# A change to a kernel

A Trainium2 kernel in raw Bass. Each change is traced through the code before it is run; then its result is given, and at the end why.

## The inputs

From the reference program:

~~~python
kernel_name = 'mk_seq_preln_d1_jaxref_r4_775e1c'
~~~

The reference program's inputs, by name, type and shape:

~~~text
L0_attn_x: float32 [16, 512, 256]
L0_attn_alpha: float32 []
L0_attn_Wq: float32 [256, 256]
L0_attn_bq: float32 [256]
L0_attn_Wk: float32 [256, 256]
L0_attn_bk: float32 [256]
L0_attn_Wv: float32 [256, 256]
L0_attn_bv: float32 [256]
L0_attn_W_o: float32 [16, 16, 16]
L0_attn_Wfc: float32 [256, 256]
L0_attn_bfc: float32 [256]
L0_ffn_W1: float32 [8, 256, 512]
L0_ffn_b1: float32 [8, 512]
L0_ffn_W3: float32 [8, 256, 512]
L0_ffn_b3: float32 [8, 512]
L0_ffn_W2: float32 [8, 512, 256]
L0_ffn_b2: float32 [8, 256]
L0_ffn_Wg: float32 [256, 8]
L0_ffn_bg: float32 [8]
L0_ffn_Wf: float32 [256, 256]
L0_ffn_bf: float32 [256]
~~~

## The kernel

This version passes the check below. Parts that the changes do not touch are left out, as marked.

~~~python
import numpy as np
import concourse.bass as bass
from concourse import mybir
from contextlib import ExitStack
F32 = mybir.dt.float32
F16 = mybir.dt.float16
BF16 = mybir.dt.bfloat16
I32 = mybir.dt.int32
U32 = mybir.dt.uint32
U16 = mybir.dt.uint16
ALU = mybir.AluOpType
ACT = mybir.ActivationFunctionType
AX = mybir.AxisListType
P = 128
B, S, D, H, HD = 16, 512, 256, 16, 16
MAX_W, MIN_W = 120, 24
HALF_MAX = MAX_W // 2
NT = S // P
NC = D // P
PAIRS = H // 2
Q = 64
NK = S // Q
ROUNDS = 2 * NK
# ... lines 24 to 27 left out
NE, HID, TOPK = 8, 512, 2
# ... lines 29 to 33 left out
META = 8
M_TOKEN, M_GATES, M_FIRST = 0, 2, 6
ROW = 2 * D + META
# ... lines 37 to 47 left out
N_MATS, MAT = 3, NC * HID
# ... lines 49 to 52 left out
def exists(b):
    return 0 <= b < B
def wait(eng, sem, value):
    if value <= 0:
        return
    eng.wait_ge(sem, value)
def wait_on_tick(nc, pool, tick, column, sem, value):
    if isinstance(value, int) and value <= 0:
        return
    pool.wait_ge(sem, value)
    nc.gpsimd.tensor_tensor(tick[:, column:column + 1], tick[:, NB:NB + 1], tick[:, NB:NB + 1], ALU.add)
LEAD_BATCHES = 2
FIRST_STEP, LAST_STEP = -1, B + 2
JOB_SLOTS = {0: ("V", 1, 0), 1: ("V", 1, 1), 2: ("T", 3, 0), 3: ("T", 3, 1), 4: ("D", -1, 0), 5: ("D", -1, 1), 6: ("QK", 3, 0),
             7: ("R", -2, 0), 9: ("QK", 3, 1), 10: ("G", -1, 0), 11: ("G", -1, 1), 12: ("QK", 3, 2), 13: ("M", 1, 0),
             14: ("G", -1, 2), 15: ("QK", 3, 3)}
def shared_bank_jobs():
# ... lines 70 to 73 left out
    for i in range(FIRST_STEP, LAST_STEP + 1):
        for n in sorted(JOB_SLOTS):
            stage, ahead, k = JOB_SLOTS[n]
# ... lines 77 to 97 left out
def loaded_expert(i):
    return (i + 1) // 2 if i % 2 and 0 <= (i + 1) // 2 < NE else None
def split_expert(i):
    return i // 2 if i % 2 == 0 and 0 <= i // 2 < NE else None
def stored_expert(i):
    return (i - 1) // 2 if i % 2 and 0 <= (i - 1) // 2 < NE else None
# ... lines 104 to 107 left out
def build_setup(nc, io, keep):
    with ExitStack() as ctx:
        def sb(name, shape, dt=F32):
            return ctx.enter_context(nc.sbuf_tensor(name, shape, dt))
        def sem(name):
            return ctx.enter_context(nc.semaphore(name))
# ... lines 114 to 142 left out
        s_w2 = [sem(f"s_w2in{p}") for p in range(2)]
        s_w2f = [sem(f"s_w2fst{p}") for p in range(2)]
        s_b2c = sem("s_b2c")
        s_b2, s_b2a, s_b2p, s_id, s_wt, s_wtc, s_wf, s_wfc, s_wcc, s_bias = (
            sem(n) for n in ("s_b2", "s_b2a", "s_b2p", "s_id", "s_wt", "s_wtc", "s_wfp", "s_wfc", "s_wcc", "s_bias"))
        s_ld, s_wo, s_wz, s_mag, s_all, s_iota, s_exp, s_exped, s_wc, s_flu = (
            sem(n) for n in ("s_ld", "s_wo", "s_wz", "s_mag", "s_all", "s_iota", "s_exp", "s_exped", "s_wc", "s_flu"))
# ... lines 150 to 152 left out
        def _(sp):
# ... lines 154 to 163 left out
            for n, dst in (("bfc", keep["bfc_row"]), ("bf", keep["bf_row"])):
                sp.dma_start(dst[:], io[n].rearrange("(a n) -> a n", a=1).to_broadcast([P, D])).then_inc(s_ld, 16)
            sp.dma_start(keep["bg_row"][:], io["bg"].rearrange("(a n) -> a n", a=1).to_broadcast([P, 8])).then_inc(s_ld, 16)
            sp.dma_start(keep["wg"][:], io["Wg"].rearrange("(c p) n -> p c n", p=P)).then_inc(s_ld, 16)
            sp.dma_start(last2[:], io["x"][:, S - 2:S, :]).then_inc(s_ld, 16)
            sp.dma_start(alpha[:], io["alpha"].to_broadcast([P, 1])).then_inc(s_ld, 16)
            for k in range(2):
                sp.dma_start(first2[:, k:k + 1], io["x"][0:1, S - 2 + k, 0:1].to_broadcast([P, 1])).then_inc(s_ld, 16)
# ... lines 172 to 174 left out
            for h in range(H):
                p0, e, half, seg = HD * (h % PAIRS), h % 2, h // 2 % 2, h // 4 % 2
# ... lines 177 to 182 left out
        def _(pool):
# ... lines 184 to 207 left out
            nc.gpsimd.partition_all_reduce(fluct_all[:], fluct[:], P, bass.bass_isa.ReduceOp.add).then_inc(s_all, 1)
        @block.scalar
        def _(act):
# ... lines 211 to 217 left out
            def copy_transposed(e):
                act.wait_ge(s_wt, e + 1)
                nc.scalar.activation(w2_t[e % 2][:], p_w2t[:, e % 2], ACT.Copy).then_inc(s_wtc, 1)
# ... lines 221 to 223 left out
            for e in range(NE):
# ... lines 225 to 229 left out
                nc.scalar.activation(w2f[e % 2][:], p_w2f[:, e % 2], ACT.Copy).then_inc(s_wfc, 1)
# ... lines 231 to 279 left out
        def _(dve):
# ... lines 281 to 287 left out
            nc.vector.memset(keep["fill_rows"][:, :, 2 * D:2 * D + 2].bitcast(I32), NOWHERE)
            dve.wait_ge(s_b2, 48)
            nc.vector.tensor_copy(b2_all[:], b2_t[:, :, :, None].to_broadcast([P, NC, NE, P])).then_inc(s_b2a, 1)
            for p in range(2):
                nc.vector.memset(keep["v"][p][:], 1.0)
            nc.vector.memset(keep["ks"][0][:], M_SCALE)
            dve.wait_ge(s_ld, LOADS)
            dve.drain()
            for k, n in enumerate(("q", "k", "v")):
                nc.vector.tensor_reduce(out=mag[:, k:k + 1], in_=w_in[n][:], axis=AX.XY, op=ALU.max, apply_absolute_value=True)
            for k in range(2):
                last = nc.vector.tensor_reduce(out=mag[:, M_BQ + k:M_BQ + k + 1], in_=b_cols[:, NC * k:NC * k + NC],
                                               axis=AX.X, op=ALU.max, apply_absolute_value=True)
            for k in range(2):
                last = nc.vector.tensor_reduce(out=mag[:, M_EB + NE * k:M_EB + NE * k + NE], in_=keep["b13"][:, k], axis=AX.X, op=ALU.max,
# ... lines 303 to 306 left out
            nc.vector.tensor_tensor(last2[:, 0, :], last2[:, 1, :], last2[:, 0, :], ALU.subtract)
            nc.vector.tensor_copy(sg[:, 0:1], alpha[:])
            nc.vector.tensor_tensor(first2[:, 0:1], first2[:, 1:2], first2[:, 0:1], ALU.subtract)
            dve.drain()
            nc.vector.tensor_reduce(out=fluct[0:B, :], in_=last2[:, 0, :], axis=AX.X, op=ALU.add,
                                    apply_absolute_value=True).then_inc(s_flu, 1)
            nc.vector.tensor_reduce(out=first2[:, 1:2], in_=first2[:, 0:1], axis=AX.X, op=ALU.max,
# ... lines 314 to 317 left out
            nc.vector.tensor_scalar(dist[Q:P, :], dist[Q:P, :], float(Q), None, ALU.add)
            nc.vector.tensor_copy(bv_wide[:], bv_cols[:, :, None].to_broadcast([P, NC, P]))
# ... lines 320 to 325 left out
            nc.vector.tensor_scalar(sg[:, 2:3], sg[:, 1:2], 1.0, None, ALU.add)
# ... lines 327 to 329 left out
            nc.vector.tensor_scalar(sg[:, 3:4], fluct_all[:], 1.0 / (B * D), None, ALU.mult)
            dve.drain()
            nc.vector.tensor_tensor(sg[:, 3:4], sg[:, 3:4], first2[:, 1:2], ALU.subtract)
            dve.drain()
            nc.vector.scalar_tensor_tensor(sg[:, 4:5], sg[:, 3:4], sg[:, 2:3], first2[:, 1:2], ALU.mult, ALU.add).then_inc(s_exp, 1)
# ... lines 335 to 337 left out
            for k in range(2):
                nc.vector.scalar_tensor_tensor(mag_all[:, M_BQ + k:M_BQ + k + 1], mag_all[:, M_WQ + k:M_WQ + k + 1], float(D),
                                               mag_all[:, M_BQ + k:M_BQ + k + 1], ALU.mult, ALU.add)
# ... lines 341 to 357 left out
            nc.vector.scalar_tensor_tensor(keep["unscale"][:, 3:4], mag_pow[:, M_BQ:M_BQ + 1], 1.0 / float(np.sqrt(HD)),
                                           mag_pow[:, M_BK:M_BK + 1], ALU.mult, ALU.mult)
            for k, n in enumerate(("q", "k", "v")):
                nc.vector.tensor_scalar(keep[f"w{n}_hi"][:], w_in[n][:], mag_inv[:, k:k + 1], None, ALU.mult)
            dve.drain()
            for k, n in enumerate(("q", "k", "v")):
                nc.vector.scalar_tensor_tensor(keep[f"w{n}_lo"][:], w_in[n][:], mag_inv[:, k:k + 1], keep[f"w{n}_hi"][:],
                                               ALU.mult, ALU.subtract)
            dve.wait_ge(s_exped, 2)
            nc.vector.tensor_scalar(sg[:, 6:7], sg[:, 5:6], 1.0, None, ALU.add)
# ... lines 368 to 370 left out
            nc.vector.tensor_scalar(sg[:, 7:8], sg[:, 6:7], float(MAX_W - MIN_W), float(MIN_W), ALU.mult, ALU.add)
# ... lines 372 to 376 left out
            nc.vector.tensor_tensor(keep["bfc_row"][:], p_w2t[:, 1, 1, 0:D], keep["bfc_row"][:], ALU.add)
            dve.drain()
def build_attention(nc, io, keep):
    with ExitStack() as ctx:
        def sb(name, shape, dt=F32):
            return ctx.enter_context(nc.sbuf_tensor(name, shape, dt))
        def pb(name, shape, dt=F32):
            return ctx.enter_context(nc.psum_tensor(name, shape, dt))
        def sem(name):
            return ctx.enter_context(nc.semaphore(name))
        xt = [sb(f"xt{p}", [P, NT, D]) for p in range(2)]
        xn = sb("xn", [P, NT, D])
# ... lines 389 to 395 stand in the diff
        qk_hi = sb("qk_hi", [P, 4, S], F16)
        qk_lo = sb("qk_lo", [P, 4, S], F16)
        probs = [sb(f"probs{p}", [P, 4, WIN]) for p in range(3)]
        out_t = sb("out_t", [P, 2, S])
        att_t = sb("att_t", [P, S])
# ... lines 401 to 403 left out
        m_rows = sb("m_rows", [Q, P], F16)
# ... lines 405 to 409 left out
        mv2 = sb("mv2", [P, NT, 2])
        rs2, var2 = sb("rs2", [P, NT]), sb("var2", [P, NT])
        lg, ge, gates = sb("lg", [P, NT, NE]), sb("ge", [P, NT, NE]), sb("gates", [P, NT, NE])
        gm, gs = sb("gm", [P, NT]), sb("gs", [P, NT])
        gw = [sb(f"gw{j}", [P, NT]) for j in range(TOPK)]
# ... lines 415 to 421 stand in the diff
        unscale = keep["unscale"]
        cnt_i, cnt_f = sb("cnt_i", [P, NE], I32), sb("cnt_f", [P, NE])
        first_f, fill_f = sb("first_f", [P, NE + 1]), sb("fill_f", [P, NE])
        mags, w_pow = sb("mags", [P, NE, N_MATS]), sb("w_pow", [P, NE, N_MATS])
        bound = sb("bound", [P, 2, NE])
        s_tab, s_mags, s_fill = sem("s_tab"), sem("s_mags"), sem("s_fill_first")
        w_mat = sb("w_mat", [P, N_MATS, MAT])
        w_hi, w_lo = sb("w_hi", [P, N_MATS, MAT], F16), sb("w_lo", [P, N_MATS, MAT], F16)
        w_sum = sb("w_sum", [P, N_MATS])
        w_mag, w_all, w_inv = sb("w_mag", [P, N_MATS]), sb("w_all", [P, N_MATS]), sb("w_inv", [P, N_MATS])
        w_rows = sb("w_rows", [P, P, N_MATS])
        s_magw, s_magr, s_wsum = sem("s_magw"), sem("s_magr"), sem("s_wsum")
        s_wld, s_wmag, s_wall, s_winv, s_whi, s_wlo, s_wst = (
            sem(n) for n in ("s_wld", "s_wmag", "s_wall", "s_winv", "s_whi", "s_wlo", "s_wst"))
# ... lines 436 to 438 left out
        p_sh = pb("p_sh", [P, 2, 512])
        mag_dram = nc.dram_tensor("mag_dram", [NE, P, N_MATS], F32, kind="Internal").ap()
        qk_dram = nc.dram_tensor("qk_dram", [2, 2, 2, D, S], F16, kind="Internal").ap()
        s_x = [sem(f"s_x{p}") for p in range(2)]
        s_xres = sem("s_xres")
# ... lines 444 to 450 stand in the diff
        s_full = [sem(f"s_full{p}") for p in range(2)]
        s_free = [sem(f"s_free{p}") for p in range(2)]
        s_xh, s_qk = sem("s_xh"), sem("s_qk")
        s_sc, s_mx = sem("s_sc"), sem("s_mx")
        s_st, s_pr, s_pv = sem("s_st"), sem("s_pr"), sem("s_pv")
        s_placed = sem("s_placed")
        s_att, s_res, s_hi2, s_lo2 = sem("s_att"), sem("s_res"), sem("s_hi2"), sem("s_lo2")
        s_taken = sem("s_taken")
        block = ctx.enter_context(nc.Block())
        STACK_DMAS = 12
        MROW_DMAS = 4
        HALF = PAIRS // 2
# ... lines 463 to 468 stand in the diff
            def load_residual(b):
                taken(sp, s_free, "D", b - 1, 1)
                sp.dma_start(x_res[:], io["x"][b].rearrange("(t p) d -> p t d", p=P)).then_inc(s_xres, 16)
            def stage(b, w):
# ... lines 473 to 493 stand in the diff
                    p0 = Q * e + 3 * HD
                    for half in range(2):
                        sp.dma_start(qs[b % 2][p0:p0 + 1, HALF * half:HALF * half + HALF, :].rearrange("a g (k q) -> a (g k) q", q=Q),
                                     m_rows[Q // 2 * e:Q // 2 * e + Q // 2, Q * half:Q * half + Q]).then_inc(s_mrow, 16)
            def store(b):
                sp.wait_ge(s_xo, b + 1)
                sp.dma_start(io["out"][b].rearrange("(t p) d -> p t d", p=P), x2[:]).then_inc(s_x2st, 16)
            load_x(0)
            load_x(1)
            for b in range(LEAD_BATCHES):
                stage(b, 0)
# ... lines 505 to 530 stand in the diff
                        sp.dma_start(keep["w_first"][part][:], io["w_split"][0, part].rearrange("p (k c) -> p k c", k=N_MATS)).then_inc(s_mags, 16)
                    sp.dma_start(mags[:], io["w_mags"].rearrange("e p k -> p e k")).then_inc(s_mags, 16)
            sp.wait_ge(s_tab, 1)
            fill(nc, sp, io, keep, 0, s_fill)
            sp.wait_ge(s_x2st, 16 * B)
            sp.wait_ge(s_fill, 16)
        @block.gpsimd
        def _(pool):
            def rstd(var, rs):
                return nc.gpsimd.tensor_tensor(rs[:], var[:], keep["neg_half"][:], ALU.pow)
            def norm(b):
                pool.wait_ge(s_mv1, b + 1)
                wait(pool, s_xn, b)
                rstd(var1, rs1)
                pool.drain()
                nc.gpsimd.tensor_tensor(shift1[:], less1[:], rs1[:], ALU.mult).then_inc(s_rs1, 1)
            def split_qk(b, k):
                taken(pool, s_free, "QK", b, k)
# ... lines 549 to 555 stand in the diff
                nc.gpsimd.tensor_copy(words[:, :, M_TOKEN:M_TOKEN + 2].bitcast(I32)[:, :, 0], keep["token"][:])
                nc.gpsimd.tensor_copy(gate_words[:, :, 0], gw[0][:])
                nc.gpsimd.tensor_copy(gate_words[:, :, 1], gw[1][:])
                nc.gpsimd.tensor_copy(words[:, :, M_FIRST:M_FIRST + 2].bitcast(F32)[:, :, 0], first[0][:])
                pool.drain()
                for t in range(1, NT):
                    nc.gpsimd.tensor_tensor(runs[:, t + 1, :], runs[:, t, :], ranks[:, 1, t, :], ALU.add)
                    pool.drain()
                nc.gpsimd.tensor_tensor(pos[:], ranks[:, 0], runs[:, 0:NT, :], ALU.add)
                pool.drain()
                nc.gpsimd.tensor_copy(runs[:, 0, :], runs[:, NT, :])
                nc.gpsimd.tensor_tensor(pos[:], pos[:], keep["region_row"][:, None, :].to_broadcast([P, NT, NE]), ALU.add)
                nc.gpsimd.tensor_scalar(keep["token"][:], keep["token"][:], float(S), 0.0, ALU.add, ALU.add)
                pool.drain()
                for j in range(TOPK):
                    nc.gpsimd.tensor_tensor(pick2[:], one[j][:], pos[:], ALU.mult)
                    pool.drain()
                    for half in (4, 2):
                        nc.gpsimd.tensor_tensor(pick2[:, :, 0:half], pick2[:, :, 0:half], pick2[:, :, half:2 * half], ALU.add)
# ... lines 575 to 596 stand in the diff
            def second_norm(b):
                pool.wait_ge(s_mv2, b + 1)
# ... lines 599 to 605 stand in the diff
                    split_qk(b, k)
            norm(2)
            for i in STEPS:
                if exists(i + 2) and i > FIRST_STEP:
# ... lines 610 to 623 stand in the diff
                    second_norm(i - 1)
                if exists(i - 2):
                    place(i - 2)
                if exists(i):
# ... lines 628 to 640 stand in the diff
                act.wait_ge(s_rs1, b + 1)
                filled(act, s_full, "T", b - 1, 1)
                for t in range(NT):
                    last = nc.scalar.activation(xn[:, t, :], xt[b % 2][:, t, :], ACT.Identity, bias=shift1[:, t:t + 1], scale=rs1[:, t:t + 1])
                last.then_inc(s_xn, 1)
            def transposed_hi(b, c):
# ... lines 647 to 650 left out
                nc.scalar.activation(xh[b % 2][:, c, :], p_sh[:, bank, :], ACT.Copy).then_inc(s_xh, 1)
            def scaled_qk(b, k):
                bank, _, full = job("QK", b, k)
                wait(act, s_qk, 4 * b + k - 3)
                wait(act, s_stage[k // 2], 32 * b)
# ... lines 656 to 660 left out
            def scaled_values(b, k):
                if k == 0:
                    wait(act, s_pv, ROUNDS * (b - 2))
                bank, _, full = job("V", b, k)
                act.wait_ge(s_full[bank], full)
                nc.scalar.activation(v[b % 3][:, 4 * k:4 * k + 4, :, 0:HD].rearrange("p j u d -> p (j u) d"),
                                     p_sh[:, bank, :].rearrange("p (n d) -> p n d", d=HD), ACT.Copy, scale=unscale[:, 2:3]).then_inc(s_free[bank], 1)
            def exps(b, n):
                r = ROUNDS * b + n
                lo, hi, _ = window(n % NK)
                act.wait_ge(s_st, r + 1)
                wait(act, s_pv, r - 2)
# ... lines 673 to 675 left out
            def maxima(b):
                bank, _, full = job("M", b, 0)
                act.wait_ge(s_full[bank], full)
                wait(act, s_mrow, 16 * MROW_DMAS * b)
                nc.scalar.activation(m_rows[:], p_sh[0:Q, bank, 0:P], ACT.Copy, scale=-1.0 / M_SCALE).then_inc(s_free[bank], 1)
            def gate_operand(b, c):
                bank, _, full = job("G", b, c)
                act.wait_ge(s_full[bank], full)
# ... lines 684 to 691 stand in the diff
                if k < 2:
                    act.dma_start(w_mat[:, k, :].rearrange("p (c h) -> p c h", c=NC),
                                  io[("W1", "W3")[k]][e].rearrange("(c p) h -> p c h", p=P)).then_inc(s_wld, 16)
                else:
                    act.dma_start(w_mat[:, k, :], io["w2f"][e]).then_inc(s_wld, 16)
            def spread_magnitudes(e, k):
# ... lines 698 to 700 left out
                else:
                    act.wait_ge(s_magw, 16 * e + 16)
                    wait(act, s_wsum, e)
                    act.dma_start(w_rows[:], mag_dram[e].rearrange("(a q) k -> a q k", a=1).to_broadcast([P, P, N_MATS])).then_inc(s_magr, 16)
            def squares(e, k):
                if k == 0:
                    act.wait_ge(s_wld, 48 * e + 48)
                    wait(act, s_wst, 48 * e)
                nc.scalar.activation(w_hi[:, k, :], w_mat[:, k, :], ACT.Square, accum_out=w_mag[:, k:k + 1]).then_inc(s_wmag, 1)
            def scaled_weights(e, k):
# ... lines 711 to 713 left out
                nc.scalar.activation(w_mat[:, k, :], w_mat[:, k, :], ACT.Copy, scale=w_inv[:, k:k + 1])
                act.drain()
                nc.scalar.activation(w_hi[:, k, :], w_mat[:, k, :], ACT.Copy).then_inc(s_whi, 1)
            def copy_ranks(b):
                bank, _, full = job("R", b, 0)
                act.wait_ge(s_full[bank], full)
                wait(act, s_placed, b)
                nc.scalar.activation(ranks[:].rearrange("p a t e -> p (a t e)"), p_sh[:, bank, 0:2 * NT * NE], ACT.Copy).then_inc(s_free[bank], 1)
# ... lines 722 to 724 left out
            for b in range(LEAD_BATCHES):
                norm(b)
# ... lines 727 to 730 left out
            for i in STEPS:
                for n in range(ROUNDS):
                    if exists(i):
                        exps(i, n)
                    if exists(i + 3) and n == 0:
                        norm(i + 3)
                    if exists(i + 1):
# ... lines 738 to 741 left out
                    if exists(i + 3):
# ... lines 743 to 746 left out
                    if exists(i - 2):
                        if n == 1:
                            gate_exp(i - 2)
                        if n == 7:
                            copy_ranks(i - 2)
                    if exists(i - 1):
                        if n in (10, 11):
                            gate_operand(i - 1, n - 10)
# ... lines 755 to 763 stand in the diff
                        if n in (0, 2):
                            spread_magnitudes(split_expert(i), n // 2)
                        if n in (10, 13, 14):
                            scaled_weights(split_expert(i), (10, 13, 14).index(n))
        @block.vector
        def _(dve):
            def over_experts(x):
                return x[:, :, None].to_broadcast([P, NT, NE])
# ... lines 772 to 774 left out
            def stats(st, mv, var, s_mv):
# ... lines 776 to 779 left out
                nc.vector.tensor_scalar(var[:], mv[:, :, 1], EPS, X_SCALE ** -2, ALU.add, ALU.mult).then_inc(s_mv, 1)
            def normalise(dst, x, mv, rs):
                for t in range(NT):
                    last = nc.vector.tensor_scalar(dst[:, t, :], x[:, t, :], mv[:, t, 0:1], rs[:, t:t + 1], ALU.subtract, ALU.mult)
                return last
            def first_stats(b):
# ... lines 786 to 789 left out
                wait(dve, s_rs1, b)
                nc.vector.tensor_scalar(less1[:], mv1[:, :, 0], -1.0, None, ALU.mult)
                nc.vector.tensor_scalar(var1[:], mv1[:, :, 1], EPS, X_SCALE ** -2, ALU.add, ALU.mult).then_inc(s_mv1, 1)
# ... lines 793 to 795 left out
            def transposed_lo(b, c):
                bank, _, _ = job("T", b, c)
                dve.wait_ge(s_xh, 2 * b + c + 1)
                nc.vector.tensor_tensor(xl[b % 2][:, c, :], p_sh[:, bank, :], xh[b % 2][:, c, :],
                                        ALU.subtract).then_inc(s_free[bank], 1)
            def magnitudes(e):
                dve.wait_ge(s_magr, 16 * e + 16)
                nc.vector.tensor_reduce(out=w_sum[:], in_=w_rows[:].rearrange("p q k -> p k q"), axis=AX.X, op=ALU.max).then_inc(s_wsum, 1)
            def weight_scales(e):
                dve.wait_ge(s_wall, e + 1)
                nc.vector.tensor_scalar(w_inv[:], w_all[:], W_TINY, None, ALU.max)
# ... lines 807 to 812 left out
            def row_max(r):
                b, gk, k = r // ROUNDS, r % ROUNDS // NK, r % NK
                lo, hi, _ = window(k)
                if r % ROUNDS == 0:
                    filled(dve, s_full, "M", b - 2, 0)
                dve.wait_ge(s_sc, r + 1)
                maxes = mx[:, b % 2, 0:Q].rearrange("p (e s k) -> p e s k", e=2, k=NK)[:, :, 2 * gk:2 * gk + 2, k]
                nc.vector.tensor_reduce(out=maxes, in_=p_max[:, :, 0:2 * WIN].rearrange("p e (s w) -> p e s w", s=2)[:, :, :, 0:hi - lo],
                                        axis=AX.X, op=ALU.max).then_inc(s_mx, 1)
            def take_out(b, gk):
                if gk == 0:
                    filled(dve, s_full, "D", b - 1, 1)
                dve.wait_ge(s_pv, ROUNDS * b + NK * gk + NK)
                for half in range(2):
                    nc.vector.transpose(out_t[:, half, :], p_out[:, half, :]).then_inc(s_taken, 1)
            def divide(b, gk):
                dve.drain()
                blocks = out_t[:].rearrange("p h (c r) -> p h c r", r=32)
                nc.vector.reciprocal(sums[:], blocks[:, :, :, HD])
                dve.drain()
                nc.vector.tensor_tensor(att_t[:].rearrange("p (c h d) -> p h c d", h=2, d=HD), blocks[:, :, :, 0:HD],
                                        sums[:, :, :, None].to_broadcast([P, 2, S // 32, HD]), ALU.mult)
                dve.drain()
                nc.vector.transpose(att[:, gk, :], att_t[:]).then_inc(s_att, 1)
            def residual(b, k):
                if k == 0:
                    dve.wait_ge(s_res, b + 1)
                    wait(dve, s_x2st, 16 * b)
                bank, _, full = job("D", b, k)
                dve.wait_ge(s_full[bank], full)
                nc.vector.tensor_tensor(x2[:, 2 * k:2 * k + 2, :], p_sh[:, bank, :].rearrange("p (t d) -> p t d", t=2),
                                        x_res[:, 2 * k:2 * k + 2, :], ALU.add).then_inc(s_free[bank], 1)
            def second_norm(b):
                dve.wait_ge(s_rs2, b + 1)
# ... lines 847 to 852 stand in the diff
                nc.vector.scalar_tensor_tensor(lg[:], p_sh[:, bank, 0:NT * NE].rearrange("p (t e) -> p t e", t=NT), 1.0 / X_SCALE,
                                               keep["bg_row"][:, None, :].to_broadcast([P, NT, NE]), ALU.mult, ALU.add).then_inc(s_free[bank], 1)
                dve.drain()
                nc.vector.tensor_reduce(out=gm[:], in_=lg[:], axis=AX.X, op=ALU.max)
                dve.drain()
                nc.vector.tensor_tensor(lg[:], lg[:], over_experts(gm), ALU.subtract).then_inc(s_lg, 1)
            def softmax_gates(b):
                dve.wait_ge(s_ge, b + 1)
                nc.vector.tensor_reduce(out=gs[:], in_=ge[:], axis=AX.X, op=ALU.add)
# ... lines 862 to 865 left out
            def choose(b, j):
                dve.drain()
                if j == 0:
                    wait(dve, s_placed, b)
                nc.vector.tensor_reduce(out=gw[j][:], in_=gates[:], axis=AX.X, op=ALU.max)
# ... lines 871 to 873 left out
                nc.vector.tensor_tensor(pick[:], one[j][:], keep["expert_row"][:, None, :].to_broadcast([P, NT, NE]), ALU.mult)
                dve.drain()
                nc.vector.tensor_reduce(out=first[j][:], in_=pick[:], axis=AX.X, op=ALU.max)
# ... lines 877 to 879 left out
                if j == 0:
                    nc.vector.scalar_tensor_tensor(gates[:], one[0][:], -2.0, gates[:], ALU.mult, ALU.add)
                else:
                    nc.vector.tensor_tensor(chosen[:], one[0][:], one[1][:], ALU.add).then_inc(s_ch, 1)
            def expert_tables():
                dve.wait_ge(s_placed, B)
                table = keep["table"]
                counts = keep["runs"][:, 0, :]
                nc.vector.tensor_scalar(cnt_i[:], counts, float(FT - 1), None, ALU.add)
                nc.vector.memset(first_f[:], 0.0)
                nc.vector.scalar_tensor_tensor(fill_f[:], keep["expert_row"][:], float(REGION), counts, ALU.mult, ALU.add)
                dve.drain()
                nc.vector.tensor_scalar(cnt_i[:], cnt_i[:], FT.bit_length() - 1, None, ALU.logical_shift_right)
                nc.vector.tensor_scalar(table[:, T_FILL, :], fill_f[:], -float(REGION), None, ALU.add)
# ... lines 894 to 897 left out
                for e in range(NE):
                    nc.vector.tensor_tensor(first_f[:, e + 1:e + 2], first_f[:, e:e + 1], cnt_f[:, e:e + 1], ALU.add)
                    dve.drain()
                nc.vector.tensor_copy(table[:, T_FIRST, :], first_f[:, 0:NE]).then_inc(s_tab, 1)
            def expert_scales():
# ... lines 903 to 906 left out
                for k in range(2):
                    nc.vector.scalar_tensor_tensor(bound[:, k, :], mags[:, :, k], BOUND, keep["b_mag"][:, k, :], ALU.mult, ALU.add)
# ... lines 909 to 928 left out
            for i in STEPS:
                for n in range(ROUNDS):
                    r = max_round(i, n)
                    if r is not None:
                        row_max(r)
                    if exists(i + 3):
                        if n in (3, 4):
                            transposed_lo(i + 3, n - 3)
                    if exists(i - 2):
# ... lines 938 to 941 left out
                    if exists(i - 1):
# ... lines 943 to 948 left out
                        if n == 7:
                            dve.drain()
                            part_stats(x2, st2, range(NT))
                            stats(st2, mv2, var2, s_mv2)
                    if exists(i):
                        if n == 9:
                            take_out(i, 0)
                        if n == 10:
                            divide(i, 0)
# ... lines 958 to 963 stand in the diff
                        if n == 5:
                            magnitudes(split_expert(i))
                        if n == 8:
                            weight_scales(split_expert(i))
                    if exists(i + 4):
# ... lines 969 to 976 left out
        def _(pe):
            def shared(stage, b, k):
                bank, free, _ = job(stage, b, k)
                wait(pe, s_free[bank], free)
                return bank
            def transposes(stage, b, c, src, ready):
                bank = shared(stage, b, c)
                if c == 0:
                    pe.wait_ge(ready, b + 1)
                for t in range(NT):
                    last = nc.tensor.transpose(p_sh[:, bank, P * t:P * t + P], src[:, t, P * c:P * c + P], keep["ident"][:])
                last.then_inc(s_full[bank], 1)
            def project(b, k):
# ... lines 990 to 995 left out
                for j, (w, x) in enumerate(terms):
# ... lines 997 to 1000 left out
            def values(b, k):
                terms = [(xh, keep["wv_hi"]), (xh, keep["wv_lo"]), (xl, keep["wv_hi"])]
                bank = shared("V", b, k)
                for j in range(4):
                    q0 = Q * (4 * k + j)
                    for term, (x, w) in enumerate(terms):
                        for c in range(NC):
                            for half in range(2):
                                last = nc.tensor.matmul(p_sh[Q * half:Q * half + Q, bank, P * j:P * j + P], x[b % 2][:, c, q0:q0 + Q],
                                                        w[:, c, P * half:P * half + P], start=(term == 0 and c == 0),
                                                        stop=(term == 2 and c == NC - 1), tile_position=(0, Q * half), skip_group_check=True)
                last.then_inc(s_full[bank], 1)
            def masked_scores(scores, n, left, right, depth):
                gk, k = n // NK, n % NK
                lo, hi, off = window(k)
                for e in range(2):
                    for half in range(2):
                        out = scores[Q * half:Q * half + Q, e, 0:2 * WIN].rearrange("p (s w) -> p s w", s=2)[:, :, 0:hi - lo]
                        nc.tensor.matmul(out, keep["ident_bf"][Q * e:Q * e + Q, Q * e:Q * e + Q],
                                         keep["mask"][Q * e:Q * e + Q, None, off:off + hi - lo].to_broadcast([Q, 2, hi - lo]), start=True,
                                         stop=False, tile_position=(Q * e, Q * half), skip_group_check=True)
                for s in range(2):
                    for e in range(2):
                        for half in range(2):
                            pr, rows_of = HALF * half + 2 * gk + s, slice(Q * e, Q * e + depth)
                            last = nc.tensor.matmul(scores[Q * half:Q * half + Q, e, WIN * s:WIN * s + hi - lo],
                                                    left[rows_of, pr, Q * k:Q * k + Q], right[rows_of, pr, lo:hi], start=False, stop=True,
                                                    tile_position=(Q * e, Q * half), skip_group_check=True)
                return last
            def score_for_max(r):
                b, n = r // ROUNDS, r % ROUNDS
                if n % NK == 0:
                    pe.wait_ge(s_stack[n // NK][b % 2], 16 * STACK_DMAS * (b // 2 + 1))
                wait(pe, s_mx, r)
                masked_scores(p_max, n, qs[b % 2], ks[b % 2], 3 * HD).then_inc(s_sc, 1)
            def score_for_exp(b, n):
                if n == 0:
                    pe.wait_ge(s_mrow, 16 * MROW_DMAS * (b + 1))
                wait(pe, s_pr, ROUNDS * b + n)
                masked_scores(p_exp, n, ks[b % 2], qs[b % 2], 3 * HD + 1).then_inc(s_st, 1)
            def weigh_values(r):
                b, gk, k = r // ROUNDS, r % ROUNDS // NK, r % NK
                lo, hi, _ = window(k)
                if r % ROUNDS == 0:
                    for j in range(2):
                        taken(pe, s_free, "V", b, j)
                if k == 0:
                    wait(pe, s_taken, 2 * (2 * b + gk))
                pe.wait_ge(s_pr, r + 1)
                for g in range(4):
                    for half in range(2):
                        rows_of = slice(Q * half, Q * half + Q)
                        last = nc.tensor.matmul(p_out[32 * g:32 * g + 32, half, lo:hi], v[b % 3][rows_of, k, 4 * gk + g, :],
                                                probs[r % 3][rows_of, g, 0:hi - lo], start=(k == 0), stop=(k == NK - 1),
                                                tile_position=(Q * half, 32 * g), skip_group_check=True)
                last.then_inc(s_pv, 1)
            def transpose_max(b):
                bank = shared("M", b, 0)
                pe.wait_ge(s_mx, ROUNDS * b + ROUNDS)
# ... lines 1060 to 1121 left out
    def sb(name, shape, dt=F32):
        return ctx.enter_context(nc.sbuf_tensor(name, shape, dt))
    keep = {"ident": sb("ident", [P, P]), "ident_h": sb("ident_h", [P, P], F16), "bf_row": sb("bf_row", [P, D]),
            "runs": sb("runs", [P, NT + 1, NE]), "expert_row": sb("expert_row", [P, NE]), "tick": sb("tick", [P, NB + 1])}
    return keep
def build_attention_kept(nc, ctx, keep):
    def sb(name, shape, dt=F32):
        return ctx.enter_context(nc.sbuf_tensor(name, shape, dt))
# ... lines 1130 to 1146 left out
    keep["qs"] = [sb(f"qs{p}", [P, PAIRS, S], F16) for p in range(2)]
    keep["ks"] = [sb(f"ks{p}", [P, PAIRS, S], F16) for p in range(2)]
    keep["v"] = [sb(f"v{p}", [P, NK, H // 2, 2 * HD]) for p in range(3)]
    keep["mx"] = sb("mx", [P, 2, P])
def build_experts(nc, io, kept):
    with ExitStack() as ctx:
        def sb(name, shape, dt=F32):
            return ctx.enter_context(nc.sbuf_tensor(name, shape, dt))
        def pb(name, shape, dt=F32):
            return ctx.enter_context(nc.psum_tensor(name, shape, dt))
        def sem(name):
            return ctx.enter_context(nc.semaphore(name))
# ... lines 1159 to 1174 left out
        s_w = [sem(f"s_w{e}") for e in range(NE)]
        s_fill, s_rows, s_t, s_tc, s_meta = sem("s_fill"), sem("s_rows"), sem("s_t"), sem("s_tc"), sem("s_meta")
        s_h, s_t1, s_t3, s_p, s_silu, s_hi, s_lo = (sem(n) for n in ("s_h13", "s_t1", "s_t3", "s_prod", "s_silu", "s_hhi", "s_hlo"))
        s_y, s_yb, s_yw, s_sc = sem("s_y"), sem("s_yb"), sem("s_yw"), sem("s_ysc")
        s_next = sem("s_next")
# ... lines 1180 to 1188 left out
        def _(sp):
            def weights(e):
                for part in range(2):
                    sp.dma_start(w[e][part][:], io["w_split"][e, part].rearrange("p (k c) -> p k c", k=N_MATS)).then_inc(s_w[e], 16)
# ... lines 1193 to 1259 left out
        def _(act):
            def copy_parts(g):
                act.wait_ge(s_t, g + 1)
                act.wait_ge(s_h, 4 * g)
                for c in range(NC):
                    nc.scalar.activation(xt[0][:, c, :], p_t[:, 0, c, :], ACT.Copy).then_inc(s_tc, 1)
            copy_parts(0)
            def body(e, j, g):
                for m in range(KC + 1):
# ... lines 1269 to 1273 left out
                    if m >= 1:
# ... lines 1275 to 1280 left out
                        nc.scalar.activation(h[0][:, k, :], hf[k % 2][:], ACT.Copy, scale=kept["h_scale"][:, e:e + 1]).then_inc(s_hi, 1)
                copy_parts(g + 1)
                act.wait_ge(s_sc, 64 * g)
                for b in range(NB):
                    if b % 2 == 0:
                        act.wait_ge(s_yb, 2 * g + b // 2 + 1)
                    nc.scalar.activation(yw[:, b, :], y[:, b, :], ACT.Copy, scale=gate[:, b:b + 1]).then_inc(s_yw, 1)
            tiles(act, body)
        @block.vector
        def _(dve):
# ... lines 1291 to 1295 left out
            def next_words():
                dve.drain()
                nc.vector.tensor_copy(meta_next[:], tile_rows[:, :, 2 * D:ROW]).then_inc(s_next, 1)
# ... lines 1299 to 1310 left out
            def split(e, g, k):
                dve.wait_ge(s_hi, 4 * g + (k + 1))
                nc.vector.scalar_tensor_tensor(h[1][:, k, :], hf[k % 2][:], kept["h_scale"][:, e:e + 1], h[0][:, k, :],
                                               ALU.mult, ALU.subtract).then_inc(s_lo, 1)
            def body(e, j, g):
                for m in range(KC):
                    dve.wait_ge(s_h, 4 * g + (m + 1))
                    dve.wait_ge(s_silu, 4 * g + max(m - 1, 0))
                    nc.vector.tensor_scalar(t3[m % 2][:], p_h[:, m % 2, 1, :], kept["undo13"][:, 1, e:e + 1], kept["b13"][:, 1, e, m:m + 1],
                                            ALU.mult, ALU.add).then_inc(s_t3, 1)
# ... lines 1321 to 1331 left out
                for k in range(2):
                    nc.vector.scalar_tensor_tensor(y[:, 2 * k:2 * k + 2, :], p_y[:, k], kept["undo2"][:, e:e + 1],
                                                   kept["b2_rows"][:, e, None, :].to_broadcast([P, 2, D]), ALU.mult, ALU.add).then_inc(s_yb, 1)
            tiles(dve, body)
        @block.gpsimd
        def _(pool):
            def body(e, j, g):
                pool.drain()
                pool.wait_ge(s_meta, g + 1)
                for b in range(NB):
                    wait_on_tick(nc, pool, kept["tick"], b, s_yw, 4 * g + (b + 1))
                    nc.gpsimd.indirect_dma_start(out=io["out"].rearrange("b s d -> (b s) d"), out_offset=bass.IndirectOffsetOnAxis(
                        ap=meta[:, b, M_TOKEN:M_TOKEN + 2].bitcast(I32), axis=0), in_=yw[:, b, :], in_offset=None,
                        bounds_check=TOKENS - 1, oob_is_err=False, compute_op=ALU.add).then_inc(s_sc, 16)
# ... lines 1346 to 1350 left out
    def sb(name, shape, dt=F32):
        return ctx.enter_context(nc.sbuf_tensor(name, shape, dt))
# ... lines 1353 to 1361 left out
def build_program(nc, io):
    io = dict(io)
    io["routed"] = nc.dram_tensor("routed", [NE * REGION, ROW], U16, kind="Internal").ap()
    io["w2f"] = nc.dram_tensor("w2f_scratch", [NE, P, MAT], F32, kind="Internal").ap()
    io["w_split"] = nc.dram_tensor("w_split", [NE, 2, P, N_MATS * MAT], F16, kind="Internal").ap()
    io["w_mags"] = nc.dram_tensor("w_mags", [NE, P, N_MATS], F32, kind="Internal").ap()
# ... lines 1368 to 1379 left out
def kernel(**inputs):
# ... lines 1381 to 1385 left out
    arrays, io = {}, {}
    for name, given in _INS.items():
# ... lines 1388 to 1399 left out
        io[name] = nc.dram_tensor(f"in_{name}", a.shape, _mybir.dt.from_np(a.dtype), kind="ExternalInput").ap()
    io["out"] = nc.dram_tensor("out_0", [B, S, D], _mybir.dt.float32, kind="ExternalOutput").ap()
# ... lines 1402 to 1404 left out
~~~

## The check

Each version is built for the chip and then run in the instruction-level simulator with its race detector on. The run must end, and the outputs must be finite and agree with the reference within bounds. A version can fail by a data race, a semaphore race, a deadlock, NaN or inf, wrong values, a read of memory that it has not written, or a refusal by the build. The simulator fills memory that was never written with NaN and refuses most reads of bytes that still belong to an earlier tile.

## Change 1, to the kernel above

~~~diff
--- before.py
+++ after.py
@@ -389,7 +389,7 @@
         x_res = sb("x_res", [P, NT, D])
         x2 = sb("x2_sb", [P, NT, D])
         x2n = sb("x2n", [P, NT, D])
-        rows = [sb(f"rows{p}", [P, NT, ROW], F16) for p in range(2)]
+        rows = [sb(f"rows{p}", [P, NT, ROW], F16) for p in range(3)]
         xh = [sb(f"xh{p}", [P, NC, S], F16) for p in range(2)]
         xl = [sb(f"xl{p}", [P, NC, S], F16) for p in range(2)]
         qf = sb("qf", [P, 4, S])
@@ -415,7 +415,7 @@
         one = [sb(f"one{j}", [P, NT, NE]) for j in range(TOPK)]
         pick, pick2, pos = sb("pick", [P, NT, NE]), sb("pick2", [P, NT, NE]), sb("pos", [P, NT, NE])
         chosen = sb("chosen", [P, NT, NE], BF16)
-        slots = [sb(f"slots{p}", [P, TOPK, NT], I32) for p in range(2)]
+        slots = [sb(f"slots{p}", [P, TOPK, NT], I32) for p in range(3)]
         slot = sb("slot", [P, NT])
         ranks, first = sb("ranks", [P, 2, NT, NE]), [sb(f"first{j}", [P, NT]) for j in range(TOPK)]
         qs, ks, v, mx = keep["qs"], keep["ks"], keep["v"], keep["mx"]
@@ -444,7 +444,7 @@
         s_stage = [sem(f"s_stage{w}") for w in range(2)]
         s_stack = [[sem(f"s_stack{gk}{p}") for p in range(2)] for gk in range(2)]
         s_mrow = sem("s_mrow")
-        s_x2st, s_scat = sem("s_x2st"), sem("s_scat")
+        s_x2st, s_scat = sem("s_x2st"), [sem(f"s_scat{p}") for p in range(3)]
         s_lg, s_ge, s_ch, s_xo = sem("s_lg"), sem("s_ge"), sem("s_ch"), sem("s_xo")
         s_mv1, s_rs1, s_xn = sem("s_mv1"), sem("s_rs1"), sem("s_xn")
         s_mv2, s_rs2, s_x2n = sem("s_mv2"), sem("s_rs2"), sem("s_x2n")
@@ -463,6 +463,9 @@
         STEPS = range(FIRST_STEP, LAST_STEP + 1)
         @block.sync
         def _(sp):
+            def after_round(i, n):
+                if exists(i):
+                    sp.wait_ge(s_st, ROUNDS * i + n + 1)
             def load_x(b):
                 wait(sp, s_xn, b - 1)
                 sp.dma_start(xt[b % 2][:], io["x"][b].rearrange("(t p) d -> p t d", p=P)).then_inc(s_x[b % 2], 16)
@@ -473,21 +476,23 @@
                 sp.wait_ge(s_qk, 4 * b + 2 * w + 2)
                 for part, src in enumerate((qk_hi, qk_lo)):
                     sp.dma_start(qk_dram[b % 2, part, w].rearrange("(m p) s -> p m s", p=P), src[:, 2 * w:2 * w + 2, :]).then_inc(s_stage[w], 16)
-            def stack(b, gk):
+            def stack(b, gk, w):
+                dst = (qs, ks)[w][b % 2]
                 wait(sp, s_st, ROUNDS * (b - 2) + NK * gk + NK)
-                for w, (dst, parts) in enumerate(((qs, (0, 1, 0)), (ks, (0, 0, 1)))):
-                    sp.wait_ge(s_stage[w], 32 * (b + 1))
-                    for e in range(2):
-                        for term, part in enumerate(parts):
-                            p0 = Q * e + HD * term
-                            src = qk_dram[b % 2, part, w].rearrange("(g e d h s) t -> g e d h (s t)", g=2, e=2, d=HD, h=2)[gk, e]
-                            sp.dma_start(dst[b % 2][p0:p0 + HD, :, :].rearrange("p (h g s) t -> p g h (s t)", h=2, g=2)[:, gk],
-                                         src).then_inc(s_stack[gk][b % 2], 16)
-            def store_weights(e):
+                sp.wait_ge(s_stage[w], 32 * (b + 1))
+                for e in range(2):
+                    for term, part in enumerate(((0, 1, 0), (0, 0, 1))[w]):
+                        p0 = Q * e + HD * term
+                        src = qk_dram[b % 2, part, w].rearrange("(g e d h s) t -> g e d h (s t)", g=2, e=2, d=HD, h=2)[gk, e]
+                        sp.dma_start(dst[p0:p0 + HD, :, :].rearrange("p (h g s) t -> p g h (s t)", h=2, g=2)[:, gk],
+                                     src).then_inc(s_stack[gk][b % 2], 16)
+            def store_high_weights(e):
+                sp.wait_ge(s_whi, 3 * e + 3)
+                sp.dma_start(io["w_split"][e, 0], w_hi[:].rearrange("p k c -> p (k c)")).then_inc(s_wst, 16)
+                sp.dma_start(io["w_mags"][e], w_all[:]).then_inc(s_wst, 16)
+            def store_low_weights(e):
                 sp.wait_ge(s_wlo, 3 * e + 3)
-                for part, src in enumerate((w_hi, w_lo)):
-                    sp.dma_start(io["w_split"][e, part], src[:].rearrange("p k c -> p (k c)")).then_inc(s_wst, 16)
-                sp.dma_start(io["w_mags"][e], w_all[:]).then_inc(s_wst, 16)
+                sp.dma_start(io["w_split"][e, 1], w_lo[:].rearrange("p k c -> p (k c)")).then_inc(s_wst, 16)
             def store_max(b):
                 taken(sp, s_free, "M", b, 0)
                 for e in range(2):
@@ -505,26 +510,34 @@
                 load_x(b + 2)
                 stage(b, 1)
                 for gk in range(2):
-                    stack(b, gk)
+                    for w in range(2):
+                        stack(b, gk, w)
             for i in STEPS:
-                if exists(i + 4) and i > FIRST_STEP:
-                    load_x(i + 4)
+                if 2 <= i + 1 < B:
+                    stack(i + 1, 1, 0)
+                    after_round(i, 1)
+                    stack(i + 1, 1, 1)
+                if stored_expert(i) is not None:
+                    store_high_weights(stored_expert(i))
                 if exists(i + 2) and i > FIRST_STEP:
+                    after_round(i, 2)
                     stage(i + 2, 1)
+                if exists(i + 5):
+                    after_round(i, 4)
+                    load_x(i + 5)
                 if exists(i):
                     load_residual(i)
                 if stored_expert(i) is not None:
-                    store_weights(stored_expert(i))
+                    store_low_weights(stored_expert(i))
                 if exists(i + 2) and i > FIRST_STEP:
-                    stack(i + 2, 0)
+                    for w in range(2):
+                        stack(i + 2, 0, w)
+                if exists(i + 3):
+                    stage(i + 3, 0)
                 if exists(i + 1):
                     store_max(i + 1)
-                if exists(i + 3):
-                    stage(i + 3, 0)
                 if exists(i - 1):
                     store(i - 1)
-                if exists(i + 2) and i > FIRST_STEP:
-                    stack(i + 2, 1)
                 if i == B - 1:
                     sp.wait_ge(s_wst, 48 * NE)
                     for part in range(2):
@@ -549,7 +562,7 @@
                 nc.gpsimd.tensor_tensor(qk_lo[:, k, :], qf[:, k, :], qk_hi[:, k, :], ALU.subtract).then_inc(s_qk, 1)
             def place(b):
                 runs = keep["runs"]
-                words = rows[b % 2][:, :, 2 * D:ROW]
+                words = rows[b % 3][:, :, 2 * D:ROW]
                 gate_words = words[:, :, M_GATES:M_GATES + 4].bitcast(F32)
                 taken(pool, s_free, "R", b, 0)
                 nc.gpsimd.tensor_tensor(runs[:, 1, :], runs[:, 0, :], ranks[:, 1, 0, :], ALU.add)
@@ -575,22 +588,19 @@
                         pool.drain()
                     nc.gpsimd.tensor_tensor(slot[:], pick2[:, :, 0], pick2[:, :, 1], ALU.add)
                     pool.drain()
-                    last = nc.gpsimd.tensor_copy(slots[b % 2][:, j, :], slot[:])
+                    last = nc.gpsimd.tensor_copy(slots[b % 3][:, j, :], slot[:])
                 last.then_inc(s_placed, 1)
                 pool.drain()
             def scatter(b, j):
                 for t in range(NT):
                     nc.gpsimd.indirect_dma_start(out=io["routed"], out_offset=bass.IndirectOffsetOnAxis(
-                        ap=slots[b % 2][:, j, t:t + 1], axis=0), in_=rows[b % 2][:, t, :].bitcast(U16), in_offset=None).then_inc(s_scat, 16)
+                        ap=slots[b % 3][:, j, t:t + 1], axis=0), in_=rows[b % 3][:, t, :].bitcast(U16), in_offset=None).then_inc(s_scat[b % 3], 16)
             def all_magnitudes(e):
                 pool.wait_ge(s_wsum, e + 1)
                 nc.gpsimd.tensor_tensor(w_all[:], w_sum[:], keep["half"][:], ALU.pow).then_inc(s_wall, 1)
             def low_weights(e, k):
                 pool.wait_ge(s_whi, 3 * e + k + 1)
                 nc.gpsimd.tensor_tensor(w_lo[:, k, :], w_mat[:, k, :], w_hi[:, k, :], ALU.subtract).then_inc(s_wlo, 1)
-            def residual_out(b):
-                pool.wait_ge(s_x2n, b + 1)
-                nc.gpsimd.tensor_tensor(x2[:], x2[:], keep["bf_row"][:, None, :].to_broadcast([P, NT, D]), ALU.add).then_inc(s_xo, 1)
             def residual_bias(b):
                 pool.wait_ge(s_xres, 16 * b + 16)
                 nc.gpsimd.tensor_tensor(x_res[:], x_res[:], keep["bfc_row"][:, None, :].to_broadcast([P, NT, D]), ALU.add).then_inc(s_res, 1)
@@ -599,7 +609,7 @@
                 rstd(var2, rs2).then_inc(s_rs2, 1)
             def low_rows(b):
                 pool.wait_ge(s_hi2, b + 1)
-                nc.gpsimd.tensor_tensor(rows[b % 2][:, :, D:2 * D], x2n[:], rows[b % 2][:, :, 0:D], ALU.subtract).then_inc(s_lo2, 1)
+                nc.gpsimd.tensor_tensor(rows[b % 3][:, :, D:2 * D], x2n[:], rows[b % 3][:, :, 0:D], ALU.subtract).then_inc(s_lo2, 1)
             for b in range(LEAD_BATCHES):
                 norm(b)
                 for k in range(4):
@@ -610,14 +620,12 @@
                     split_qk(i + 2, 3)
                 if exists(i - 2):
                     low_rows(i - 2)
-                if exists(i - 3):
-                    scatter(i - 3, 0)
-                    scatter(i - 3, 1)
                 if split_expert(i) is not None:
                     all_magnitudes(split_expert(i))
                 if stored_expert(i) is not None:
-                    for k in range(N_MATS):
-                        low_weights(stored_expert(i), k)
+                    low_weights(stored_expert(i), 2)
+                if exists(i - 3):
+                    scatter(i - 3, 0)
                 if exists(i + 3):
                     split_qk(i + 3, 0)
                 if exists(i - 1):
@@ -628,13 +636,17 @@
                     residual_bias(i)
                 if exists(i + 3):
                     split_qk(i + 3, 1)
-                if exists(i - 1):
-                    residual_out(i - 1)
+                if exists(i + 4):
+                    norm(i + 4)
                 if exists(i + 3):
                     split_qk(i + 3, 2)
-                if exists(i + 4):
-                    norm(i + 4)
-            pool.wait_ge(s_scat, 16 * TOPK * NT * B)
+                if exists(i - 3):
+                    scatter(i - 3, 1)
+                if split_expert(i) is not None:
+                    low_weights(split_expert(i), 0)
+                    low_weights(split_expert(i), 1)
+            for p in range(3):
+                pool.wait_ge(s_scat[p], 16 * TOPK * NT * len(range(p, B, 3)))
         @block.scalar
         def _(act):
             def norm(b):
@@ -684,8 +696,8 @@
                 nc.scalar.activation(xt2[:, c, :], p_sh[:, bank, :], ACT.Copy).then_inc(s_free[bank], 1)
             def high_rows(b):
                 act.wait_ge(s_x2n, b + 1)
-                wait(act, s_scat, 128 * (b - 1))
-                nc.scalar.activation(rows[b % 2][:, :, 0:D], x2n[:], ACT.Copy).then_inc(s_hi2, 1)
+                wait(act, s_scat[b % 3], 128 * (b // 3))
+                nc.scalar.activation(rows[b % 3][:, :, 0:D], x2n[:], ACT.Copy).then_inc(s_hi2, 1)
             def load_weights(e, k):
                 if k == 0:
                     wait(act, s_wlo, 3 * e)
@@ -755,9 +767,8 @@
                         if n == 11:
                             high_rows(i - 1)
                     if loaded_expert(i) is not None:
-                        if n == 9:
-                            for k in range(N_MATS):
-                                load_weights(loaded_expert(i), k)
+                        if n in (8, 9, 10):
+                            load_weights(loaded_expert(i), n - 8)
                         if n in (13, 14, 15):
                             squares(loaded_expert(i), n - 13)
                     if split_expert(i) is not None:
@@ -847,6 +858,9 @@
                 filled(dve, s_full, "G", b - 1, 1)
                 wait(dve, s_lo2, b)
                 normalise(x2n, x2, mv2, rs2).then_inc(s_x2n, 1)
+            def residual_out(b):
+                dve.drain()
+                nc.vector.tensor_tensor(x2[:], x2[:], keep["bf_row"][:, None, :].to_broadcast([P, NT, D]), ALU.add).then_inc(s_xo, 1)
             def logits(b):
                 bank, _, full = job("G", b, 2)
                 dve.wait_ge(s_full[bank], full)
@@ -958,6 +972,8 @@
                     if exists(i - 1):
                         if n == 9:
                             second_norm(i - 1)
+                        if n == 11:
+                            residual_out(i - 1)
                         if n == 15:
                             logits(i - 1)
                     if split_expert(i) is not None:
~~~

### Trace

1. Hunks in diff order.
- `rows`, `slots`: two copies become three, +4·520·2 = 4160 B and +32 B per partition.
- `s_scat`: one semaphore becomes a list of three.
- SP gains `after_round`, a wait on `s_st`.
- `stack` takes `w` and is issued per operand. `store_weights` becomes a high and a low part on `s_wst`.
- SP loop reordered: `stack(i+1,1,*)` leads, `load_x(i+5)` replaces `load_x(i+4)`, and `stage(i+3,0)` moves before `store_max(i+1)`.
- Pool: indices `b % 3`; scatters split; `residual_out` removed; `low_weights` split over two steps; `norm(i+4)` earlier; the final wait is on three semaphores.
- ACT: `high_rows` waits on `s_scat[b % 3]`; `load_weights` spread over n = 8, 9, 10.
- DVE: `residual_out` at n = 11.

2. Is a `rows`/`slots` copy free before batch b writes it? `high_rows(b)` waits `s_scat[b % 3]` at `128 * (b // 3)`.
- Earlier batches of the same residue number b//3: b=2 gives 0, b=3 gives 1, b=15 gives 5. Each contributes 8 DMAs of 16, which is 128.
- Pool's `low_rows(b)` waits `s_hi2 >= b+1`, and `place(b)` follows it on Pool. So the word and slot writes inherit ACT's wait.
- Scatter(b) reads after `low_rows` and `place`, whose drains stand between.
- Scatter(b) itself comes after `high_rows(b)`, so no later increment can fill the count. The full total is required, as the Trainium skill demands for DMA completions.
- At the end: residues 0, 1, 2 have 6, 5, 5 batches, totals 768, 640, 640, matching `len(range(p, B, 3))`. Closed.

3. Does splitting the scatters mix batches? Place(b) runs at step b+2. Scatter(b,0) comes before place(b+1) at step b+3, and scatter(b,1) comes after it. Place(b+1) writes copy (b+1)%3, a different one. Place(b+3) is at step b+5, behind step 2's wait. ACT's `high_rows(b+3)` at step b+4 needs scatters issued at step b+3, so no cycle. The last scatter, batch 15, falls at step 18 = LAST_STEP. Closed.

4. Does `load_x(i+5)` overwrite live x? `wait(sp, s_xn, b - 1)` with b=i+5 demands i+4 norms, so norm(i+3) is finished, and (i+3)%2 = (i+5)%2. ACT does norm(i+3) at n=0 of step i.
- Trip i=-1: loads 0 to 3 were made in the lead; load 4 waits for norm(2), which ACT does at step -1.
- Trip i=10: load 15; afterwards `exists` is false. Every batch is loaded once.
- `after_round(i,4)` needs `s_st >= 16i+5`, which lies before the values first used at step i+1. Closed.

5. `stage` has only the wait `s_qk >= 4*b+2*w+2`. What keeps `stage(i+3,0)` from overwriting `qk_dram[(i+1)%2,:,0]` while `stack(i+1,1,0)` still reads it? Formerly `store_max(i+1)` came first, and its M bank implied that all maxima of batch i+1 were done. That wait now comes later, and the stack is issued in the same step.
- The remaining route: `stage(i+3,0)` needs `s_qk` from `split_qk(i+3,1)`, which needs the QK bank of k=1, which PE fills at slot n=9.
- PE passes `s_stack[1][...]` at maximum round 8 of batch i+1. DVE calls `row_max` once per n, and M for i+1 stands at slot 13, needing `s_mx` through round 15. With one round per n, round 15 is due by n=13 and round 8 by n=6, before slot 9.
- So PE's in-order wait on all 12 stack DMAs precedes the QK matmul, then ACT, Pool and SP. The PE loop and `max_round` are left out, but slot 13 constrains them. Ordered.

6. `stage(i+2,1)` against `stack(i,1,1)`: the latter is issued at step i-1. Split_qk(i+2,3) depends on QK at slot 15 of step i-1, after PE's wait on that stack. Ordered.

7. Can `s_stage` be met by the wrong stage? `stack(i+1,1,0)` waits for 32(i+2) while stage(i+2,0) is already in flight. `stack(i+1,0,0)` on the same SP stream waited for the same value at step i-1, before that stage was issued. Stage(i+1,0) was therefore fully landed. For w=1, stage(i+2,1) is issued after this wait. Closed.

8. `stack(b,gk,w)` per operand: 2·3 DMAs for each w, two w, 12 in all, equal to `STACK_DMAS`. Batches are 0 and 1 in the lead, 2 to 15 after, for both gk: `2 <= i+1 < B` gives i=1..14. The reuse wait for gk=1 is `s_st >= 16(b-2)+16`, as before.

9. Does `after_round(i,1)` before `stack(i+1,1,1)` close a cycle? PE needs that stack at maximum round 8. The cycle would need round 8 queued before `score_for_exp(i,1)`, a lead of about seven rounds. M at slot 13 suggests a lead of about three or four. The exact `max_round` is left out, which leaves a residual risk.

10. Does the earlier `norm(i+4)` on Pool block? It waits for DVE's first statistics of i+4 and ACT's norm(i+3). Neither depends on split_qk(i+3,2): ACT's `wait(act, s_qk, 4*b+k-3)` refers to the preceding batch, and stage(i+3,1) belongs to the next step. `stage(i+3,0)` needs only split k=1, preceded by second_norm, place and residual_bias. None of them needs `store_max(i+1)`. Closed.

11. Weights. For even i=2e, ACT raises `s_whi` at n = 10, 13, 14. Pool does low k=0, 1 at the end of that step and k=2 early in the next, where `stored_expert(i+1) = e`. `s_wlo` still counts 3 per expert.
- Store high waits `s_whi 3e+3`; w_all is visible through s_wall, DVE's w_inv, ACT, s_whi (the scaled_weights wait on w_inv is in left-out lines).
- Three DMAs still give 48 on `s_wst`. `squares(e,0)` waits 48e before overwriting w_hi; the new w_lo and w_all writes descend from it.
- `load_weights(e,0)` at n=8 waits `s_wlo 3e`; k=1, 2 follow in ACT order. SP reaches store_low after `load_residual(i)`, which needs D slot 5, before ACT's n=13. Closed.

12. `residual_out` on DVE: x2 and bf_row are both 128-partition SBUF tensors, fp32, legal, and start in one quadrant.
- The skill says same-engine program order does not make a read-after-write safe; here `dve.drain()` stands between second_norm's reading of x2 and the in-place add.
- Pool's x2n wait goes with the removed function. `s_xo` is incremented once per b, and `store` waits b+1. The next residual waits `s_x2st 16*b`. Closed.

13. Space grows by 4192 B per partition and two semaphores. The total cannot be formed from the printed lines, which leaves a smaller risk.

14. Forecast: the version should pass. The riskiest access is the `qk_dram` overwrite by `stage(i+3,0)`; `sp.wait_ge(s_qk, 4 * b + 2 * w + 2)` closes it through PE's stack wait. The remaining doubts are the unseen lead of `max_round` and the space total.

Verdict before the run: it passes the check (chance of passing: 80 in 100).

### Result

The version passed the check. It also gave the right result on a Trainium2 chip.

## Why change 1 passed

A near version failed with a semaphore race:

~~~text
SemaphoreRace: Activation (I-3326) waits for semaphore $149 s_scat >= 128, which can be met by Pool (I-1580) (incremented it to 80), Pool (I-1583) (incremented it to 96), Pool (I-1586) (incremented it to 112), Pool (I-1589) (incremented it to 128) and also by Pool (I-1598) (incremented it to 144), Pool (I-1601) (incremented it to 160), Pool (I-1604) (incremented it to 176), Pool (I-1607) (incremented it to 192): on hardware the wait may pass after either.
~~~

From that version to this one:

~~~diff
--- before.py
+++ after.py
@@ -445,5 +445,5 @@
         s_stack = [[sem(f"s_stack{gk}{p}") for p in range(2)] for gk in range(2)]
         s_mrow = sem("s_mrow")
-        s_x2st, s_scat = sem("s_x2st"), sem("s_scat")
+        s_x2st, s_scat = sem("s_x2st"), [sem(f"s_scat{p}") for p in range(3)]
         s_lg, s_ge, s_ch, s_xo = sem("s_lg"), sem("s_ge"), sem("s_ch"), sem("s_xo")
         s_mv1, s_rs1, s_xn = sem("s_mv1"), sem("s_rs1"), sem("s_xn")
@@ -595,5 +595,5 @@
                 for t in range(NT):
                     nc.gpsimd.indirect_dma_start(out=io["routed"], out_offset=bass.IndirectOffsetOnAxis(
-                        ap=slots[b % 3][:, j, t:t + 1], axis=0), in_=rows[b % 3][:, t, :].bitcast(U16), in_offset=None).then_inc(s_scat, 16)
+                        ap=slots[b % 3][:, j, t:t + 1], axis=0), in_=rows[b % 3][:, t, :].bitcast(U16), in_offset=None).then_inc(s_scat[b % 3], 16)
             def all_magnitudes(e):
                 pool.wait_ge(s_wsum, e + 1)
@@ -646,5 +646,6 @@
                     low_weights(split_expert(i), 0)
                     low_weights(split_expert(i), 1)
-            pool.wait_ge(s_scat, 16 * TOPK * NT * B)
+            for p in range(3):
+                pool.wait_ge(s_scat[p], 16 * TOPK * NT * len(range(p, B, 3)))
         @block.scalar
         def _(act):
@@ -696,5 +697,5 @@
             def high_rows(b):
                 act.wait_ge(s_x2n, b + 1)
-                wait(act, s_scat, 128 * (b - 2))
+                wait(act, s_scat[b % 3], 128 * (b // 3))
                 nc.scalar.activation(rows[b % 3][:, :, 0:D], x2n[:], ACT.Copy).then_inc(s_hi2, 1)
             def load_weights(e, k):
@@ -859,4 +860,5 @@
                 normalise(x2n, x2, mv2, rs2).then_inc(s_x2n, 1)
             def residual_out(b):
+                dve.drain()
                 nc.vector.tensor_tensor(x2[:], x2[:], keep["bf_row"][:, None, :].to_broadcast([P, NT, D]), ALU.add).then_inc(s_xo, 1)
             def logits(b):
~~~

The place that could break most easily is the reuse of a `rows`/`slots` copy. `high_rows(b)` overwrites `rows[b % 3]`, which the scatters of batch b-3 read. The line that keeps it right is `wait(act, s_scat[b % 3], 128 * (b // 3))`. Each batch adds 8·16 = 128 to the semaphore of its own copy, and the next batch to add there is b itself. Its scatters come after Pool's `low_rows(b)`, which waits for `s_hi2` from `high_rows(b)`, so no later increment can fill the count.

The near version used one `s_scat` and `128 * (b - 2)`. For b = 3 the wait is 128. Batch 0's second half raises the count to 80, 96, 112 and 128, and batch 1's first half raises it to 144, 160, 176 and 192. Scatter(1,0) comes after `low_rows(2)` only, so it can be in flight beside scatter(0,1); the message lists both groups.

The deciding rule is in the message, and the Trainium skill's DMA page agrees: two DMAs in flight on one semaphore can fill each other's count.

The starting kernel also had one semaphore. With two copies it waited for `128 * (b - 1)`, and the next scatter, of batch b-1, followed `low_rows(b)` on Pool, hence `high_rows(b)`.

The trace in hindsight. The forecast was right. Step 2 decided it: the count per copy is 128 for each earlier batch of that copy, and "Scatter(b) itself comes after `high_rows(b)`". The near version kept that order but lacked the count per copy: on its one semaphore the next increments came from batch b-2, whose first half of scatters does not wait for `high_rows(b)`.



Step 5 leaned on left-out PE and `max_round` lines, and step 11 on a left-out wait on w_inv. Step 9's lead of "three or four" rounds was a guess. The pass settles for the build and simulator that no cycle arises and that the 4192 B fit; the run on the chip also ended with the right result.

To carry over. When a buffer read by DMAs gains a copy, check whether the next batch's DMAs can now be in flight at the reuse wait. If they share the semaphore and are not ordered after the increments that the wait counts, its count no longer names the batch, and one semaphore per copy does.
